# A change to a kernel

A Trainium2 kernel in raw Bass. Each change is traced through the code before it is run; then its result is given, and at the end why.

## The inputs

From the reference program:

~~~python
kernel_name = 'mk_decoder_postln_d1_seqx_r4_29e252'
~~~

The reference program's inputs, by name, type and shape:

~~~text
x: float32 [16, 256, 512]
ctx_2048: float32 [16, 256, 512]
L0_attn_Wq: float32 [512, 512]
L0_attn_bq: float32 [512]
L0_attn_Wk: float32 [512, 512]
L0_attn_bk: float32 [512]
L0_attn_Wv: float32 [512, 512]
L0_attn_bv: float32 [512]
L0_attn_Wo: float32 [512, 512]
L0_attn_bo: float32 [512]
L0_xattn_time_decay: float32 [512]
L0_xattn_time_first: float32 [512]
L0_ffn_W_gate: float32 [16, 512]
L0_ffn_W_qkv: float32 [1536, 512]
~~~

## The kernel

This version passes the check below. Parts that the changes do not touch are left out, as marked.

~~~python
import concourse.bass as bass
from concourse import mybir
from collections import namedtuple
from contextlib import ExitStack
NB, S, D = 16, 256, 512
NH, HD = 16, 32
P = 128
CC = D // P
TT = S // P
NG = 4
HG = NH // NG
VW = 2 * HD
SCALE = float(HD) ** -0.5
# ... lines 14 to 20 stand in the diff
PF_JOBS, PF_X2, PF_Q, PF_K, PF_V = 7, 0, 1, 3, 5
A_JOBS, A_M, A_OT = 8, (0, 1, 3, 5), (2, 4, 6, 7)
A_M_FIRST, A_OT_FIRST = (0, 1, 2, 4), (3, 5, 6, 7)
F_JOBS, F_KT, F_M = 5, 0, (1, 2, 3, 4)
F_LINKS, F_LINK_K3, F_LINK_PICKED = 25, 11, 15
A_LINKS, W_LINKS = 5, 1
TILES = 3 * NG
W_JOBS, W_X1J, W_YJ, W_X2J, W_GATE, W_GATE_T = 7, 0, 2, 4, 5, 6
CONSTS = 2
LAST = NB - 1
Rec = namedtuple("Rec", "max e1 e2 d key ev val y")
def build(nc, x_d, xT_d, ctxT_d, weights_d, gate_d, ch_bias_d, row_bias_d, decay_d, first_d, out_d):
    f32, f32r, bf16 = mybir.dt.float32, mybir.dt.float32r, mybir.dt.bfloat16
    ALU, ACT, AX = mybir.AluOpType, mybir.ActivationFunctionType, mybir.AxisListType
    V, A, T, G = nc.vector, nc.scalar, nc.tensor, nc.gpsimd
    ctx = ExitStack()
    with ctx:
        def sb(name, shape, dt=f32):
            return ctx.enter_context(nc.sbuf_tensor(name, shape, dt))
# ... lines 40 to 45 left out
        def sem(name):
            return ctx.enter_context(nc.semaphore(name))
# ... lines 48 to 53 left out
        HC = CC // 2
        behind = NH * S * 4 * (NG - 1) // NG
        half, longer = HC * S * 4, (HC * (S + 1) * 4 + 31) // 32 * 32
        k_stack, far_max, far_e2, far_d, far_e1, far_key, w_key, w_e1 = overlaid(
            "k_stack_region", NH * S * 4, ("k_stack", [P, NH, S], f32r, 0),
            ("far_max", [P, HC, S + 1], f32, 0), ("far_e2", [P, HC, S + 1], f32, longer),
            ("far_d", [P, HC, S], f32, 2 * longer), ("far_e1", [P, HC, S], f32, 2 * longer + half),
            ("far_key", [P, HC, S], f32, 2 * longer + 2 * half),
# ... lines 62 to 70 left out
        k_hi, far_ev, far_y = overlaid("k_hi_region", CC * S * 4, ("k_hi", [P, CC, S], f32r, 0),
                                       ("far_ev", [P, HC, S], f32, 0), ("far_y", [P, HC, S], f32, half))
# ... lines 73 to 76 left out
        xa = sb("xa", [P, TT, D])
# ... lines 78 to 135 left out
        load_w = [[sem(f"load_w{w}_{c}") for c in range(CC if w < W_O else 1)] for w in range(NW)]
        load_b, x0_hi, x0_lo, gate_split = sem("load_b"), sem("x0_hi"), sem("x0_lo"), sem("gate_split")
        load_c, load_xr, load_xa = sem("load_c"), sem("load_xr"), sem("load_xa")
        load_v = [sem(f"load_v{i}") for i in range(2)]
        load_far = [sem(f"load_far{i}") for i in range(2)]
        w_split_hi, w_split_lo, w_split_late = sem("w_split_hi"), sem("w_split_lo"), sem("w_split_late")
        consts, zero_done = sem("consts"), sem("zero_done")
        xt_hi_ready, xt_ready, xa_ready = sem("xt_hi_ready"), sem("xt_ready"), sem("xa_ready")
        a_job, a_free, f_job, f_free = sem("a_job"), sem("a_free"), sem("f_job"), sem("f_free")
        pa_job, pa_free, pf_job, pf_free = sem("pa_job"), sem("pa_free"), sem("pf_job"), sem("pf_free")
        pa_hi, pf_hi, ot_hi, x2_hi = sem("pa_hi"), sem("pf_hi"), sem("ot_hi"), sem("x2_hi")
        a_sq, a_max, f_sq, f_max = sem("a_sq"), sem("a_max"), sem("f_sq"), sem("f_max")
        a_mhi, f_mhi = sem("a_mhi"), sem("f_mhi")
        a_sk, a_exp, f_sk, f_exp = sem("a_sk"), sem("a_exp"), sem("f_sk"), sem("f_exp")
        a_pv, a_och, f_pv, f_och = sem("a_pv"), sem("a_och"), sem("f_pv"), sem("f_och")
        a_po, a_norm, f_po, f_norm = sem("a_po"), sem("a_norm"), sem("f_po"), sem("f_norm")
        a_stk = [sem(f"a_stk{g}") for g in range(NG)]
        f_stk = [sem(f"f_stk{g}") for g in range(NG)]
        a_mrow = [sem(f"a_mrow{g}") for g in range(NG)]
        f_mrow = [sem(f"f_mrow{g}") for g in range(NG)]
# ... lines 156 to 162 stand in the diff
        g_ready, g_summed = sem("g_ready"), sem("g_summed")
        stored = sem("stored")
        dve_a, dve_w, dve_f, dve_once = sem("dve_a"), sem("dve_w"), sem("dve_f"), sem("dve_once")
        pool_w, pool_once, act_once = sem("pool_w"), sem("pool_once"), sem("act_once")
        pool_ln = [sem(f"pool_ln{n}") for n in range(3)]
        ln_biased = sem("ln_biased")
        def raw(w, c):
            return w_raw[:, w, c, :]
        def first_batch(b):
            return isinstance(b, int) and b == 0
        def max_job(b, g):
            return (A_M_FIRST if first_batch(b) else A_M)[g]
        def out_job(b, g):
            return (A_OT_FIRST if first_batch(b) else A_OT)[g]
        def is_last(b):
            return isinstance(b, int) and b == LAST
        near = Rec(w_max, w_e1, w_e2, w_d, w_key, w_ev, w_val, w_y)
        far = Rec(far_max, far_e1, far_e2, far_d, far_key, far_ev, far_val, far_y)
        def is_far(b, c):
            return is_last(b) and c >= HC
        def rec(b, c):
            return far if is_far(b, c) else near
        def half_bank(b, half):
            return pp if is_last(b) and half == 1 else pw
# ... lines 187 to 196 left out
        def wait(eng, s, value):
            if not isinstance(value, int) or value > 0:
                eng.wait_ge(s, value)
        class Chain:
# ... lines 201 to 205 left out
            def wait(self):
                self.eng.wait_ge(self.s, self.base + self.n)
            def link(self, ins):
                self.mark(ins)
                self.wait()
# ... lines 211 to 216 left out
        def _(sp):
            def load_xr_of(b, stk, count):
                for g in range(NG):
                    wait(sp, stk[g], count)
# ... lines 221 to 224 left out
            def stack_max(b, g, job, s_mhi, s_free, mrow):
                wait(sp, s_mhi, NG * b + g + 1)
                for part in range(2):
                    if part:
                        wait(sp, s_free, job + 1)
# ... lines 230 to 232 left out
            def load_ctx(b, c):
                if is_far(b, c):
                    wait(sp, pa_free, PA_JOBS * (b + 1))
                elif c >= HC:
                    wait(sp, w_den, 2 * (CC * b + c - HC + 1))
                s_load = (load_far if is_far(b, c) else load_v)[c % HC]
                sp.dma_start(rec(b, c).val[:, c % HC, :], ctxT_d[b, P * c:P * (c + 1)]).then_inc(s_load, 16)
            def store(b):
                wait(sp, x3_ready, b + 1)
                sp.dma_start(out_d[b].rearrange("(c p) d -> p c d", p=P), xb[:]).then_inc(stored, 16)
            def q_stacks(b, jobs, job, s_free, groups, s_used, used, stk):
                if jobs is not None:
                    wait(sp, s_free, jobs * b + job + 2)
                for g in groups:
                    if s_used is not None:
                        wait(sp, s_used, used + 3 * (g + 1))
                    for lo, src in ((0, q_hi), (HD, q_hi), (2 * HD, q_lo)):
                        stack(q_stack, lo, src, g, stk[g])
            def k_stacks(b, groups):
                if groups[0] == 0:
                    wait(sp, pa_hi, 4 * b + PA_K + 2)
                if groups[0] == NG - 1:
                    wait(sp, w_ones, b + 1)
                for g in groups:
                    stack(k_stack, 0, k_hi, g, a_stk[g])
                    stack(k_stack, 2 * HD, k_hi, g, a_stk[g])
                    if g == 0:
                        wait(sp, pa_free, PA_JOBS * b + PA_K + 2)
# ... lines 261 to 264 left out
            def load_x(b):
                wait(sp, x2_ready, b)
                sp.dma_start(xa[:], x_d[b].rearrange("(c p) d -> p c d", p=P)).then_inc(load_xa, 16)
# ... lines 268 to 271 left out
            def iteration(t, last=False):
# ... lines 273 to 285 left out
                wait(sp, dve_f, F_LINKS * b + F_LINK_PICKED)
# ... lines 287 to 349 left out
        def _(pe):
            def products(out, lhs, rhs, middle=None, at=CC // 2, each=None):
                for c in range(CC):
                    if each is not None:
                        each(c)
                    if middle is not None and c == at:
# ... lines 356 to 365 left out
            def channels_out(bank, w, pair, middle=None, each=None):
                for i in range(2):
                    if middle is not None and i == 1:
# ... lines 369 to 376 left out
            def scores_sq(b, g, tiles, stk, per, key, s_sq, s_max):
                if tiles[0] == 0:
                    pe.wait_ge(stk[g], per * (b + 1))
                for i in tiles:
# ... lines 381 to 384 left out
                    if i == 0:
                        for k in range(HG):
                            h = HG * g + k
                            T.matmul(out[:, P * k:P * (k + 1)], q_stack[0:3 * HD, h, 0:P], key(h, 0, P, 3 * HD),
                                     start=(k == 0), stop=False, skip_group_check=True)
                        mm = mask(out[:].rearrange("p (h k) -> p h k", h=HG), mask_qk, HG)
                    else:
                        for k in range(2):
                            h = HG * g + 2 * (i - 1) + k
                            T.matmul(out[:, S * k:S * (k + 1)], q_stack[0:3 * HD, h, P:S], key(h, 0, S, 3 * HD),
# ... lines 395 to 397 left out
            def max_transpose(s_max, count, s_before, before, s_job):
                pe.wait_ge(s_max, count)
                wait(pe, s_before, before)
                T.transpose(pt[0:HG * TT, 0:P], neg_max[:].rearrange("p h c -> p (h c)"),
                            ident[:]).then_inc(s_job, 1)
            def scores_sk(b, g, tiles, mrow, key, s_sk, s_exp, shared):
# ... lines 404 to 406 left out
                for i in tiles:
# ... lines 408 to 411 left out
                    if shared:
                        h = HG * g + (2 * i if i < 2 else 0)
                        heads, lo, q = (2, 0, slice(0, S)) if i < 2 else (HG, P, slice(P, S))
                        T.matmul(out[:].rearrange("p (h q) -> p h q", h=heads), key(h, lo, P, rows),
                                 q_stack[0:rows, h:h + heads, q], start=True, stop=False, skip_group_check=True)
                    elif i < 2:
                        for k in range(2):
                            h = HG * g + 2 * i + k
                            T.matmul(out[:, S * k:S * (k + 1)], key(h, 0, P, rows), q_stack[0:rows, h, :],
                                     start=(k == 0), stop=False, skip_group_check=True)
                    else:
                        for k in range(HG):
                            h = HG * g + k
                            T.matmul(out[:, P * k:P * (k + 1)], key(h, P, P, rows), q_stack[0:rows, h, P:S],
# ... lines 426 to 453 left out
            def out_transpose(b, g):
                pe.wait_ge(a_norm, NG * b + g + 1)
                wait(pe, a_free, A_JOBS * b + out_job(b, g))
# ... lines 457 to 459 left out
            def turn_half(bank, src, half):
                for i in range(HC):
                    for c in range(TT):
                        ch = P * (HC * half + i)
                        mm = T.transpose(bank[:, S * i + P * c:S * i + P * (c + 1)], src[:, c, ch:ch + P], ident[:])
                return mm
            def x1_transpose(b, half):
                pe.wait_ge(x1_ready, b + 1)
                if half_bank(b, half) is pw:
                    wait(pe, w_free, W_JOBS * b + W_X1J + half)
                turn_half(half_bank(b, half), xa, half).then_inc(w_job, 1)
            def x2_transpose(b):
                pe.wait_ge(x2_ready, b + 1)
                pe.wait_ge(w_free, W_JOBS * b + W_X2J)
                turn_half(pw, x2_of(b), 0).then_inc(w_job, 1)
                pe.wait_ge(pa_free, values_done(b + 1))
                turn_half(pp, x2_of(b), 1).then_inc(pf_job, 1)
            def y_transpose(b, half):
                pe.wait_ge(w_yr, CC * b + HC * (half + 1))
                pe.wait_ge(w_free, W_JOBS * b + (W_YJ if half_bank(b, half) is pp else W_YJ + half))
                src, bank = rec(b, HC * half).y, half_bank(b, half)
                for c in range(TT):
                    for i in range(HC):
                        at = HC * P * c + P * i
                        mm = T.transpose(bank[:, at:at + P], src[:, i, P * c:P * (c + 1)], ident[:])
                mm.then_inc(w_job, 1)
# ... lines 486 to 492 left out
            def project_a(b, job, middle=None):
# ... lines 494 to 511 left out
                else:
                    if job == PA_Q:
                        pe.wait_ge(xt_ready, b + 1)
                    if job == PA_WO:
                        wait(pe, pf_free, PF_JOBS * b)
# ... lines 517 to 519 left out
                    elif job != PA_WO:
                        wait(pe, pa_free, PA_JOBS * b + job)
# ... lines 522 to 531 left out
            def project_f(b, job, middle=None):
                if job == PF_Q:
                    pe.wait_ge(w_free, W_JOBS * b + W_X2J + 1)
                weight_split(b, W_FQ if job < PF_K else W_FK if job < PF_V else W_FV)
                bank = bank_f(b, job)
                if bank is po and job == PF_Q + 1:
# ... lines 538 to 546 left out
            def key_transpose(b, s_before, before):
                pe.wait_ge(dve_f, F_LINKS * b + F_LINK_K3)
                wait(pe, s_before, before)
# ... lines 550 to 553 left out
            def gate_logits(b):
                pe.wait_ge(w_free, W_JOBS * b + W_GATE)
                products(pw[0:NH, 0:S], lambda c: (gate_hi[:, c, :], gate_lo[:, c, :]), tokens(0, S)).then_inc(w_job, 1)
            def gate_transpose(b):
                pe.wait_ge(w_free, W_JOBS * b + W_GATE_T)
                for c in range(TT):
                    mm = T.transpose(pw[:, P * c:P * (c + 1)], logit_t[:, P * c:P * (c + 1)], ident[:])
                mm.then_inc(w_job, 1)
# ... lines 562 to 569 left out
            def max_a(b, g, s_before=None, before=0):
                if s_before is None:
                    s_before, before = a_free, A_JOBS * b + max_job(b, g)
                max_transpose(a_max, TILES * b + 3 * (g + 1), s_before, before, a_job)
            def max_f(b, g, s_before=None, before=0):
                if s_before is None:
# ... lines 576 to 585 left out
            def iteration(t, last=False):
# ... lines 587 to 592 left out
                y_transpose(b, 1)
                pe.wait_ge(pa_free, values_done(t))
                wait(pe, f_norm, NG * b)
                wait(pe, a_norm, NG * t)
# ... lines 597 to 626 left out
                wait(pe, a_max, TILES * a_done)
# ... lines 628 to 632 left out
                wait(pe, a_exp, TILES * a_done)
# ... lines 634 to 636 left out
                wait(pe, f_free, F_JOBS * b + F_M[0] + 1)
                out_transpose(t, 3)
                sq_f(b, 1, 2)
                wait(pe, a_norm, NG * a_done)
# ... lines 641 to 653 left out
                x1_transpose(t, 0)
# ... lines 655 to 663 left out
                x1_transpose(t, 1)
# ... lines 665 to 671 left out
                wait(pe, f_max, TILES * t)
                wait(pe, a_max, TILES * (t + 1))
                sq_a(t + 1, 0, 0, 1, 2)
                turn_f(b, 3)
                def between():
                    y_transpose(t, 0)
# ... lines 678 to 685 left out
            def opening():
# ... lines 687 to 692 left out
                pe.wait_ge(w_ones, 1)
# ... lines 694 to 708 left out
                    values_a(0, g)
                turn_a(0, NG - 1)
                out_transpose(0, NG - 1)
                project_a(0, PA_WO)
                project_a(0, PA_WO + 1)
                project_a(1, PA_Q)
                x1_transpose(0, 0)
                project_a(1, PA_Q + 1)
                x1_transpose(0, 1)
                project_a(1, PA_K)
                project_a(1, PA_K + 1)
                project_a(1, PA_V)
                pe.wait_ge(a_max, TILES)
                sq_a(1, 0, 0, 1, 2)
                max_a(1, 0)
                pe.wait_ge(a_exp, TILES)
                sk_a(1, 0, 0, 1)
                y_transpose(0, 0)
# ... lines 727 to 737 stand in the diff
                sq_f(b, 3, 2)
                max_f(b, 3)
                values_f(b, 2)
# ... lines 741 to 750 stand in the diff
                gate_logits(b)
                project_f(b, PF_Q + 1)
                gate_transpose(b)
                project_f(b, PF_K)
                project_f(b, PF_K + 1)
                project_f(b, PF_V)
                key_transpose(b, a_free, A_JOBS * NB)
                pe.wait_ge(f_free, F_JOBS * b + F_KT + 1)
                sq_f(b, 0, 0, 1, 2)
                project_f(b, PF_V + 1)
                max_f(b, 0)
                sq_f(b, 1, 0, 1, 2)
                for g in range(NG):
                    sk_f(b, g, 0, 1)
                    if g:
                        turn_f(b, g - 1)
                    if g + 1 < NG:
                        max_f(b, g + 1)
# ... lines 769 to 784 left out
        def _(act):
            def split_hi(w, *chunks):
                for c in chunks or range(CC):
                    act.wait_ge(load_w[w][c if w < W_O else 0], 16)
                    A.activation(w_hi[:, w, c, :], raw(w, c), ACT.Copy).then_inc(w_split_hi, 1)
            def exps(b, g, tiles, s_sk, s_exp):
                for i in tiles:
# ... lines 792 to 797 left out
                    A.activation(dst, sk[n % 2][:], ACT.Exp, scale=SCALE).then_inc(s_exp, 1)
# ... lines 799 to 802 left out
            def value_copy(b, g, s_pv, s_och):
                act.wait_ge(s_pv, NG * b + g + 1)
                A.activation(o_ch[:].rearrange("p h q -> p (h q)"), po[:], ACT.Copy).then_inc(s_och, 1)
# ... lines 806 to 809 left out
            def out_hi(b, g):
# ... lines 811 to 814 left out
                A.activation(k_hi[:, g, :], pt[:, 0:S], ACT.Identity, bias=ch_bias[:, 2, g:g + 1])\
                    .then_inc(ot_hi, 1)
            def row_hi(job, s_job, s_read, read, s_mhi):
                act.wait_ge(s_job, job + 1)
                wait(act, s_read, read)
                A.activation(max_rows[:, 0, :], pt[0:HG * TT, 0:P], ACT.Copy).then_inc(s_mhi, 1)
# ... lines 821 to 824 left out
            def row_hi_f(b, g, s_read=None, read=0):
                if g:
                    s_read, read = f_mrow[g - 1], 32 * (b + 1)
                row_hi(F_JOBS * b + F_M[g], f_job, s_read, read, f_mhi)
            def carry_exps(b, c):
                i = c % HC
                if i == 0:
                    act.wait_ge(w_even, HC * b + c // HC + 1)
                else:
                    act.wait_ge(w_free, W_JOBS * b + W_X1J + c // HC + 1)
                w = rec(b, c)
                A.activation(w.e2[:, i, 1:S + 1], w.d[:, i, :], ACT.Relu, scale=-1.0)
                A.activation(w.e1[:, i, :], w.d[:, i, :], ACT.Relu)
                A.activation(w.d[:, i, :], w.d[:, i, :], ACT.Relu, scale=-1.0, bias=now_cap[:, c:c + 1])\
                    .then_inc(w_relu, 1)
                act.wait_ge(w_relu, CC * b + c + 1)
                A.activation(w.e2[:, i, 1:S + 1], w.e2[:, i, 1:S + 1], ACT.Exp, scale=-1.0).then_inc(w_first, 1)
                A.activation(w.e1[:, i, :], w.e1[:, i, :], ACT.Exp, scale=-1.0).then_inc(w_carry, 1)
# ... lines 843 to 848 stand in the diff
                wait(act, pa_job, PA_JOBS * (b - 1) + PA_WO)
                A.activation(xt_hi[:], x_raw[:], ACT.Copy).then_inc(xt_hi_ready, 1)
            def qk_hi(b, job):
                which, n = (0, job - PA_Q) if job < PA_K else (1, job - PA_K)
                dst = (q_hi, k_hi)[which]
                act.wait_ge(pa_job, PA_JOBS * b + job + 1)
                for i in range(2):
                    c = 2 * n + i
                    e = A.activation(dst[:, c, :], bank_of(b, job)[:, S * i:S * (i + 1)], ACT.Identity,
                                     bias=ch_bias[:, which, c:c + 1])
                e.then_inc(pa_hi, 1)
            def value_out(b, c):
                act.wait_ge(pa_job, PA_JOBS * b + PA_V + c + 1)
                if first_batch(b) and c == 0:
                    act.wait_ge(pa_free, PA_V)
                bank = bank_of(b, PA_V + c)
                A.activation(v_a[:, c, :, 0:HD], bank[:].rearrange("p (h d) -> p h d", h=NH), ACT.Copy)\
                    .then_inc(pa_free, 1)
            def fq_hi(b, n):
                act.wait_ge(pf_job, PF_JOBS * b + PF_Q + n + 1)
                A.activation(q_hi[:, 2 * n:2 * n + 2, :].rearrange("p c t -> p (c t)"), bank_f(b, PF_Q + n)[:], ACT.Copy)\
                    .then_inc(pf_hi, 1)
            def gate_sums(b):
                act.wait_ge(g_ready, b + 1)
                for c in range(TT):
                    e = A.activation(g_exp[:, c, :], logit[:, c, :], ACT.Exp, bias=g_nmax[:, c:c + 1],
                                     accum_out=g_sum[:, c:c + 1])
                e.then_inc(g_summed, 1)
            def third_norm(b):
                act.wait_ge(ln_biased, b + 1)
                x = x2_of(b)
                for c in range(TT):
                    e = A.activation(x[:, c, :], x[:, c, :], ACT.Identity, scale=rstd[:, 2, c:c + 1],
# ... lines 882 to 888 left out
            def iteration(t, last=False):
# ... lines 890 to 916 left out
                exps_f(b, 0, 2)
                if not last:
                    x_split_hi(t + 1)
                out_hi(t, 3)
                copy_f(b, 0)
                row_hi_f(b, 1)
                exps_f(b, 1, 0, 1)
                exps_f(b, 1, 2)
                if last:
                    return
                qk_hi(t + 1, PA_Q)
                copy_f(b, 1)
                row_hi_f(b, 2)
                qk_hi(t + 1, PA_Q + 1)
                carry_exps(t, 0)
                exps_f(b, 2, 0, 1)
                carry_exps(t, 1)
                now_exps(t, 0)
# ... lines 935 to 944 stand in the diff
                copy_f(b, 3)
                carry_exps(t, 3)
# ... lines 947 to 953 stand in the diff
                    act.wait_ge(s_job, count)
                    A.activation(xt_hi[:, HC * half:HC * (half + 1), :].rearrange("p c t -> p (c t)"), bank[:],
                                 ACT.Copy).then_inc(x2_hi, 1)
            def load_weight(w):
                act.dma_start(w_raw[:, w, :, :], weights_d[w].rearrange("c p d -> p c d")).then_inc(load_w[w][0], 16)
            def opening():
                act.wait_ge(load_xr, 16)
                for c in range(CC):
                    A.activation(xt_hi[:, c, :], x_raw[:, c, :], ACT.Copy)\
                        .then_inc(x0_hi if c < CC - 1 else xt_hi_ready, 1)
                split_hi(W_Q)
                act.wait_ge(load_c, 16 * 4)
                split_hi(W_K, 0, 1)
                qk_hi(0, PA_Q)
                split_hi(W_K, 2, 3)
                qk_hi(0, PA_Q + 1)
                split_hi(W_V, 0, 1)
                qk_hi(0, PA_K)
                split_hi(W_V, 2, 3)
                qk_hi(0, PA_K + 1)
                A.activation(gate_hi[:], gate, ACT.Copy).then_inc(gate_split, 1)
                A.activation(decay[:], decay[:], ACT.Exp).then_inc(act_once, 1)
                act.wait_ge(act_once, 1)
                A.activation(decay[:], decay[:], ACT.Copy, scale=-1.0).then_inc(act_once, 1)
# ... lines 978 to 995 left out
                exps_a(0, 2, 2)
                out_hi(0, 1)
                split_hi(W_O, 2, 3)
                copy_a(0, 2)
                load_weight(W_FV)
                exps_a(0, 3, 0, 1)
                exps_a(0, 3, 2)
                out_hi(0, 2)
                copy_a(0, 3)
                x_split_hi(1)
                out_hi(0, 3)
                split_hi(W_FQ)
                split_hi(W_FK)
                qk_hi(1, PA_Q)
                act.wait_ge(dve_once, 3)
                carry_exps(0, 0)
                qk_hi(1, PA_Q + 1)
                carry_exps(0, 1)
# ... lines 1014 to 1019 stand in the diff
                carry_exps(0, 3)
# ... lines 1021 to 1027 stand in the diff
                row_hi_f(b, 2)
                copy_f(b, 1)
                carry_exps(LAST, 0)
                carry_exps(LAST, 1)
                now_exps(LAST, 0)
                exps_f(b, 2, 0, 1)
# ... lines 1034 to 1045 stand in the diff
                third_norm(b)
                act.wait_ge(x3_ready, b + 1)
                act.dma_start(out_d[b].rearrange("(c p) d -> p c d", p=P), xb[:]).then_inc(stored, 16)
                b = LAST
                fq_hi(b, 0)
                fq_hi(b, 1)
                gate_sums(b)
                row_hi_f(b, 0, f_mrow[NG - 1], 32 * b)
                exps_f(b, 0, 0, 1)
                row_hi_f(b, 1)
                exps_f(b, 0, 2)
                copy_f(b, 0)
                exps_f(b, 1, 0, 1)
                row_hi_f(b, 2)
                exps_f(b, 1, 2)
                copy_f(b, 1)
                exps_f(b, 2, 0, 1)
                row_hi_f(b, 3)
                exps_f(b, 2, 2)
# ... lines 1065 to 1076 left out
        def _(dve):
            def split_lo(w, *chunks):
                for c in chunks or range(CC):
                    dve.wait_ge(w_split_hi, CC * w + c + 1)
                    V.tensor_tensor(w_lo[:, w, c, :], raw(w, c), w_hi[:, w, c, :].bitcast(f32),
                                    ALU.subtract).then_inc(w_split_lo, 1)
# ... lines 1083 to 1092 left out
            def rows(b, g, s_mhi, s_free):
                dve.wait_ge(s_mhi, NG * b + g + 1)
                V.tensor_tensor(max_rows[:, 1, :], pt[0:HG * TT, 0:P], max_rows[:, 0, :].bitcast(f32),
                                ALU.subtract).then_inc(s_free, 1)
# ... lines 1097 to 1102 left out
            def rows_f(b, g):
                rows(b, g, f_mhi, f_free)
            def normalise(ch, b, g, s_po, s_norm):
                dve.wait_ge(s_po, NG * b + g + 1)
                o = po[:].rearrange("p (n d) -> p n d", d=VW)
                ch.link(V.reciprocal(o_rec[:], o[:, :, HD]))
                last_op = V.tensor_tensor(o_tok[:].rearrange("p c (h d) -> p (c h) d", h=HG), o[:, :, 0:HD],
                                          o_rec[:].unsqueeze(2).to_broadcast([P, TT * HG, HD]), ALU.mult)
# ... lines 1111 to 1119 left out
            def ln_apply(n, b, src, dst, ready):
                dve.wait_ge(ln_rstd[n], b + 1)
                for c in range(TT):
                    i = V.tensor_scalar(dst[:, c, :], src[:, c, :], meanvar[:, n, c, 0:1], rstd[:, n, c:c + 1],
                                        ALU.subtract, ALU.mult)
                i.then_inc(ready, 1)
            def recurrence_start(b, c):
                i, w = c % HC, rec(b, c)
                k = half_bank(b, c // HC)[:, S * i:S * (i + 1)]
                dve.wait_ge(w_job, W_JOBS * b + W_X1J + c // HC + 1)
                if c >= HC and not is_far(b, c):
                    dve.wait_ge(w_den, 2 * (CC * b + c - HC + 1))
                V.tensor_tensor_scan(w.max[:, i, 1:S + 1], decay[:, c:c + 1].to_broadcast([P, S]), k,
                                     START_MAX, ALU.add, ALU.max).then_inc(w_pp, 1)
                V.memset(w.d[:, i, 0:1], -START_MAX)
                dve.wait_ge(w_pp, CC * b + c + 1)
                delta = V.scalar_tensor_tensor(w.d[:, i, 1:S], k[:, 1:S], decay[:, c:c + 1], w.max[:, i, 1:S],
                                               ALU.subtract, ALU.subtract)
                delta.then_inc(w_free if i == HC - 1 else w_even, 1)
            def sums(b, c):
                i, w = c % HC, rec(b, c)
                dve.wait_ge(w_carry, CC * b + c + 1)
                dve.wait_ge(w_evr, CC * b + c + 1)
                V.tensor_tensor_scan(w.e2[:, i, 1:S + 1], w.e1[:, i, :], w.e2[:, i, 1:S + 1], 0.0,
                                     ALU.mult, ALU.add)
# ... lines 1145 to 1158 stand in the diff
            def second_norm(b):
                if not is_last(b):
                    wait(dve, stored, 16 * b)
                ln_apply(1, b, xa, x2_of(b), x2_ready)
            def x2_split_lo(b, half):
                dve.wait_ge(x2_hi, 2 * b + half + 1)
                part = slice(HC * half, HC * (half + 1))
                bank, s_free = ((pw, w_free), (pp, pf_free))[half]
                V.tensor_tensor(xt_lo[:, part, :].rearrange("p c t -> p (c t)"), bank[:],
                                xt_hi[:, part, :].rearrange("p c t -> p (c t)").bitcast(f32), ALU.subtract)\
                    .then_inc(s_free, 1)
            def qk_lo(b, job):
                which, n = (0, job - PA_Q) if job < PA_K else (1, job - PA_K)
                hi, lo = (q_hi, k_hi)[which], (q_lo, k_lo)[which]
                dve.wait_ge(pa_hi, 4 * b + job + 1)
                for i in range(2):
                    c = 2 * n + i
                    o = V.scalar_tensor_tensor(lo[:, c, :], bank_of(b, job)[:, S * i:S * (i + 1)], ch_bias[:, which, c:c + 1],
                                               hi[:, c, :].bitcast(f32), ALU.add, ALU.subtract)
                o.then_inc(pa_free, 1)
            def fq_lo(b, n):
                dve.wait_ge(pf_hi, 2 * b + n + 1)
                V.tensor_tensor(q_lo[:, 2 * n:2 * n + 2, :].rearrange("p c t -> p (c t)"), bank_f(b, PF_Q + n)[:],
                                q_hi[:, 2 * n:2 * n + 2, :].rearrange("p c t -> p (c t)").bitcast(f32),
                                ALU.subtract).then_inc(pf_free, 1)
            def out_lo(b, g):
                dve.wait_ge(ot_hi, NG * b + g + 1)
                V.scalar_tensor_tensor(k_lo[:, g, :], pt[:, 0:S], ch_bias[:, 2, g:g + 1],
                                       k_hi[:, g, :].bitcast(f32), ALU.add, ALU.subtract).then_inc(a_free, 1)
# ... lines 1188 to 1191 left out
            def first_residual(b, c):
# ... lines 1193 to 1195 left out
                V.tensor_tensor(xa[:, c, :], pp[:], xa[:, c, :], ALU.add).then_inc(pa_free, 1)
            def first_stats(ch, b):
                dve.wait_ge(pa_free, PA_JOBS * (b + 1))
                ln_stats(ch, 0, xa)
            def gate_out(b):
                dve.wait_ge(w_job, W_JOBS * b + W_GATE + 1)
                V.tensor_copy(logit_t[0:NH, :], pw[0:NH, 0:S]).then_inc(w_free, 1)
            def gating(ch, b):
                dve.wait_ge(w_job, W_JOBS * b + W_GATE_T + 1)
                V.tensor_copy(logit[:], pw[:, 0:TT * P].rearrange("p (c h) -> p c h", c=TT)[:, :, 0:NH]).then_inc(w_free, 1)
                dve.wait_ge(w_free, W_JOBS * (b + 1))
                ch.mark(V.tensor_reduce(g_max, logit[:], AX.X, ALU.max))
                V.tensor_reduce(g_nmax, logit[:], AX.X, ALU.max, negate=True).then_inc(g_ready, 1)
                ch.wait()
                ch.link(V.tensor_tensor(g_eq[:], logit[:], g_max.unsqueeze(2).to_broadcast([P, TT, NH]),
                                        ALU.is_equal))
                ch.link(V.tensor_tensor(g_rank[:], g_eq[:], rank[:].unsqueeze(1).to_broadcast([P, TT, NH]),
                                        ALU.mult))
# ... lines 1214 to 1216 left out
            def gate_value(ch, b):
                assert ch.n == F_LINK_K3
                dve.wait_ge(g_summed, b + 1)
                ch.link(V.reciprocal(g_val[:], g_sum[:]))
            def pick(ch, b, job, c, dst):
                dve.wait_ge(pf_job, PF_JOBS * b + job + c + 1)
                V.tensor_tensor(picked, bank_f(b, job + c)[:].rearrange("p (h d) -> p h d", h=NH),
                                g_ind[:, c, :].unsqueeze(2).to_broadcast([P, NH, HD]), ALU.mult).then_inc(pf_free, 1)
                dve.wait_ge(pf_free, PF_JOBS * b + job + c + 1)
                ch.link(V.tensor_reduce(dst[:, c, :], picked.rearrange("p h d -> p d h"), AX.X, ALU.add))
            def pick_key(ch, b, c):
                pick(ch, b, PF_K, c, k_sel)
                ch.link(V.tensor_copy(k3[:, c, 0:3:2, :], k_sel[:, c, :].unsqueeze(1).to_broadcast([P, 2, HD])))
                ch.link(V.tensor_tensor(k3[:, c, 1, :], k_sel[:, c, :], k3[:, c, 0, :].bitcast(f32), ALU.subtract))
            def pick_value(ch, b, c):
                pick(ch, b, PF_V, c, v_sel)
                ch.link(V.tensor_scalar(v_f[:, c, 0:HD], v_sel[:, c, :], g_val[:, c:c + 1], None, ALU.mult))
            def third_residual(ch, b, g):
                normalise(ch, b, g, f_po, f_norm)
                dve.wait_ge(f_norm, NG * b + g + 1)
                cols = slice(P * g, P * (g + 1))
                x = x2_of(b)[:, :, cols]
                ch.link(V.tensor_tensor(x, x, o_tok[:], ALU.add))
            def iteration(t, last=False):
                b = t - 1
                cha = Chain(dve, dve_a, A_LINKS, t)
                chf, chy = Chain(dve, dve_f, F_LINKS, b), Chain(dve, dve_w, W_LINKS, b)
# ... lines 1244 to 1250 left out
                second_norm(b)
# ... lines 1252 to 1262 left out
                gating(chf, b)
# ... lines 1264 to 1266 left out
                pick_key(chf, b, 0)
                normalise_a(cha, t, 2)
                pick_key(chf, b, 1)
# ... lines 1270 to 1272 left out
                assert chf.n == F_LINK_K3
                maxima_f(b, 0)
                gate_value(chf, b)
                pick_value(chf, b, 0)
                rows_f(b, 0)
                normalise_a(cha, t, 3)
                pick_value(chf, b, 1)
                assert chf.n == F_LINK_PICKED + 1
                maxima_f(b, 1)
                out_lo(t, 3)
                rows_f(b, 1)
                first_residual(t, 0)
                third_residual(chf, b, 0)
# ... lines 1286 to 1289 left out
                ln_apply(0, t, xa, xa, x1_ready)
                maxima_f(b, 2, 2)
                if last:
                    return chf
                qk_lo(t + 1, PA_Q)
                recurrence_start(t, 0)
                rows_f(b, 2)
                recurrence_start(t, 1)
                third_residual(chf, b, 1)
# ... lines 1299 to 1304 left out
                rows_f(b, 3)
# ... lines 1306 to 1308 left out
                third_residual(chf, b, 2)
# ... lines 1310 to 1317 left out
                third_residual(chf, b, 3)
                ln_stats(chf, 2, xb)
                chf.close()
# ... lines 1321 to 1330 left out
            V.memset(now_high[:], NOW_HIGH)
            V.memset(minus_one, -1.0)
            V.memset(minus_half, -0.5).then_inc(consts, 1)
            def opening():
                cha = Chain(dve, dve_a, A_LINKS, 0)
                for c in range(CC):
# ... lines 1337 to 1340 left out
                    V.tensor_tensor(xt_lo[:, c, :], x_raw[:, c, :], xt_hi[:, c, :].bitcast(f32), ALU.subtract)\
# ... lines 1342 to 1353 left out
                V.tensor_tensor(gate_lo[:], gate, gate_hi[:].bitcast(f32), ALU.subtract)
                dve.wait_ge(act_once, 2)
                V.tensor_tensor(now_cap[:], first[:], decay[:], ALU.add).then_inc(dve_once, 1)
                dve.wait_ge(dve_once, 2)
                V.tensor_scalar(now_cap[:], now_cap[:], -1.0, NOW_HIGH, ALU.mult, ALU.add).then_inc(dve_once, 1)
# ... lines 1359 to 1382 left out
                ln_apply(0, 0, xa, xa, x1_ready)
# ... lines 1384 to 1386 left out
                qk_lo(1, PA_Q + 1)
                sums(0, 0)
                sums(0, 1)
                recurrence_start(0, 2)
                qk_lo(1, PA_K)
                divide(0, 0)
                qk_lo(1, PA_K + 1)
                divide(0, 1)
                recurrence_start(0, 3)
                sums(0, 2)
                maxima_a(1, 0, 0, 1)
                maxima_a(1, 0, 2)
                rows_a(1, 0)
                sums(0, 3)
                divide(0, 2)
                second_residual(0, 0)
            def ending(chf):
                b = LAST - 1
# ... lines 1405 to 1412 stand in the diff
                sums(LAST, 0)
                sums(LAST, 1)
                maxima_f(b, 3, 0, 1)
                divide(LAST, 0)
                sums(LAST, 2)
                maxima_f(b, 3, 2)
                rows_f(b, 3)
                divide(LAST, 1)
                sums(LAST, 3)
                third_residual(chf, b, 2)
# ... lines 1423 to 1436 stand in the diff
                fq_lo(b, 0)
                gate_out(b)
                fq_lo(b, 1)
                gating(chf, b)
                pick_key(chf, b, 0)
                pick_key(chf, b, 1)
                dve.wait_ge(f_job, F_JOBS * b + F_KT + 1)
                V.tensor_copy(kf_stack[0:3 * HD, :], pt[0:3 * HD, 0:S]).then_inc(f_free, 1)
                maxima_f(b, 0)
                gate_value(chf, b)
                pick_value(chf, b, 0)
                rows_f(b, 0)
                maxima_f(b, 1)
                pick_value(chf, b, 1)
                rows_f(b, 1)
                maxima_f(b, 2)
                third_residual(chf, b, 0)
                rows_f(b, 2)
                maxima_f(b, 3)
                third_residual(chf, b, 1)
                rows_f(b, 3)
                third_residual(chf, b, 2)
                third_residual(chf, b, 3)
                ln_stats(chf, 2, x_last)
                chf.close()
# ... lines 1462 to 1467 left out
        def _(pool):
            def inverse_std(b, n):
                pool.wait_ge(ln_stat[n], b + 1)
                G.tensor_tensor(var_eps[:, n, :], meanvar[:, n, :, 1], eps[:], ALU.add).then_inc(pool_ln[n], 1)
                pool.wait_ge(pool_ln[n], 2 * b + 1 if n == 2 else b + 1)
                G.tensor_tensor(rstd[:, n, :], var_eps[:, n, :], minus_half, ALU.pow).then_inc(ln_rstd[n], 1)
            def third_bias(b):
                G.tensor_tensor(neg_mean, meanvar[:, 2, :, 0], minus_one, ALU.mult).then_inc(pool_ln[2], 1)
                pool.wait_ge(pool_ln[2], 2 * (b + 1))
                pool.wait_ge(ln_rstd[2], b + 1)
                G.tensor_tensor(ln_bias, neg_mean, rstd[:, 2, :], ALU.mult).then_inc(ln_biased, 1)
            def add_bo(b):
                pool.wait_ge(load_xa, 16 * (b + 1))
                for c in range(TT):
                    i = G.tensor_tensor(xa[:, c, :], xa[:, c, :], bo_row[:], ALU.add)
                i.then_inc(xa_ready, 1)
            def x_split_lo(b):
                pool.wait_ge(xt_hi_ready, b + 1)
                G.tensor_tensor(xt_lo[:], x_raw[:], xt_hi[:].bitcast(f32), ALU.subtract).then_inc(xt_ready, 1)
            now, after = slice(1, S + 1), slice(0, S)
            def weighted(b, c):
                i, w = c % HC, rec(b, c)
                if c >= HC and not is_far(b, c):
                    pool.wait_ge(w_yr, CC * b + c - HC + 1)
                pool.wait_ge(w_first, CC * b + c + 1)
                if is_far(b, c):
                    pool.wait_ge(load_far[i], 16)
                else:
                    pool.wait_ge(load_v[i], 16 * (HC * b + c // HC + 1))
                G.tensor_tensor(w.ev[:, i, :], w.e2[:, i, now], w.val[:, i, :], ALU.mult).then_inc(w_evr, 1)
            def products(b, c):
                i, w = c % HC, rec(b, c)
                ch = Chain(pool, pool_w, CC, b)
                ch.n = c
                pool.wait_ge(w_scan, CC * b + c + 1)
                pool.wait_ge(w_now, CC * b + c + 1)
                G.tensor_tensor(w.key[:, i, :], w.e2[:, i, after], w.d[:, i, :], ALU.add).then_inc(w_den, 1)
                ch.mark(G.tensor_tensor(w.ev[:, i, :], w.d[:, i, :], w.val[:, i, :], ALU.mult))
                ch.wait()
                G.tensor_tensor(w.ev[:, i, :], w.max[:, i, after], w.ev[:, i, :], ALU.add).then_inc(w_den, 1)
# ... lines 1508 to 1517 stand in the diff
                G.memset(k_stack[3 * HD:3 * HD + 2, NH - HG:, :].bitcast(f32), 1.0).then_inc(w_ones, 1)
                pool.wait_ge(w_ones, b + 2)
            G.memset(ident[:], 0.0).then_inc(zero_done, 1)
            G.memset(mask_qk[:], 0.0).then_inc(zero_done, 1)
            G.memset(mask_kq[:], 0.0).then_inc(zero_done, 1)
            G.iota(rank[:], pattern=[[-1, NH]], base=NH, channel_multiplier=0,
                   allow_small_or_imprecise_dtypes=True).then_inc(zero_done, 1)
            pool.wait_ge(zero_done, 4)
            G.affine_select(out=ident[:], in_=ident[:], compare_op=ALU.not_equal, fill=1.0, base=0,
                            pattern=[[-1, P]], channel_multiplier=1).then_inc(pool_once, 1)
            G.affine_select(out=mask_qk[:], in_=mask_qk[:], compare_op=ALU.is_ge, fill=MASKED, base=0,
                            pattern=[[-1, P]], channel_multiplier=1).then_inc(pool_once, 1)
            G.affine_select(out=mask_kq[:], in_=mask_kq[:], compare_op=ALU.is_ge, fill=MASKED, base=0,
                            pattern=[[1, P]], channel_multiplier=-1).then_inc(pool_once, 1)
            pool.wait_ge(pool_once, 3)
            G.tensor_copy(ident_b[:], ident[:]).then_inc(consts, 1)
            pool.wait_ge(consts, CONSTS)
            G.memset(k_stack[3 * HD:3 * HD + 2, :, :].bitcast(f32), 1.0).then_inc(w_ones, 1)
            pool.wait_ge(w_ones, 1)
            def split_lo(w):
                for c in range(CC):
                    pool.wait_ge(w_split_hi, CC * w + c + 1)
                    G.tensor_tensor(w_lo[:, w, c, :], raw(w, c), w_hi[:, w, c, :].bitcast(f32),
                                    ALU.subtract).then_inc(w_split_late, 1)
# ... lines 1542 to 1630 left out
~~~

## The check

Each version is built for the chip and then run in the instruction-level simulator with its race detector on. The run must end, and the outputs must be finite and agree with the reference within bounds. A version can fail by a data race, a semaphore race, a deadlock, NaN or inf, wrong values, a read of memory that it has not written, or a refusal by the build. The simulator fills memory that was never written with NaN and refuses most reads of bytes that still belong to an earlier tile.

## Change 1, to the kernel above

~~~diff
--- before.py
+++ after.py
@@ -14,7 +14,7 @@
 EPS = 1e-5
 MASKED = -1e30
 START_MAX = -1e38
-NOW_HIGH = 60.0
+NOW_HIGH = 40.0
 W_Q, W_K, W_V, W_O, W_FQ, W_FK, W_FV = range(7)
 NW = 7
 PA_JOBS, PA_Q, PA_K, PA_V, PA_WO = 8, 0, 2, 4, 6
@@ -156,7 +156,7 @@
         w_job, w_free = sem("w_job"), sem("w_free")
         w_pp, w_even, w_relu = sem("w_pp"), sem("w_even"), sem("w_relu")
         w_carry, w_first, w_now, w_evr, w_scan = sem("w_carry"), sem("w_first"), sem("w_now"), sem("w_evr"), sem("w_scan")
-        w_den, w_rec, w_yr, w_ones = sem("w_den"), sem("w_rec"), sem("w_yr"), sem("w_ones")
+        w_den, w_rec, w_yr, w_ones, w_log, w_inv, w_raw_y = sem("w_den"), sem("w_rec"), sem("w_yr"), sem("w_ones"), sem("w_log"), sem("w_inv"), sem("w_raw_y")
         ln_stat = [sem(f"ln_stat{n}") for n in range(3)]
         ln_rstd = [sem(f"ln_rstd{n}") for n in range(3)]
         x1_ready, x2_ready, x3_ready = sem("x1_ready"), sem("x2_ready"), sem("x3_ready")
@@ -727,11 +727,11 @@
             def ending():
                 b = LAST - 1
                 sq_f(b, 2, 2)
+                x1_transpose(LAST, 0)
                 max_f(b, 2)
+                x1_transpose(LAST, 1)
                 values_f(b, 1)
                 turn_f(b, 1)
-                x1_transpose(LAST, 0)
-                x1_transpose(LAST, 1)
                 sk_f(b, 2, 0, 1)
                 sq_f(b, 3, 0, 1)
                 sk_f(b, 2, 2)
@@ -741,10 +741,10 @@
                 turn_f(b, 2)
                 sk_f(b, 3, 0, 1)
                 sk_f(b, 3, 2)
+                y_transpose(LAST, 0)
                 values_f(b, 3)
+                y_transpose(LAST, 1)
                 turn_f(b, 3)
-                y_transpose(LAST, 0)
-                y_transpose(LAST, 1)
                 b = LAST
                 x2_transpose(b)
                 project_f(b, PF_Q)
@@ -843,6 +843,13 @@
             def now_exps(b, c):
                 d = rec(b, c).d[:, c % HC, :]
                 A.activation(d, d, ACT.Exp, scale=-1.0, bias=now_high[:, 0:1]).then_inc(w_now, 1)
+            def inverse(b, c):
+                w, i = rec(b, c), c % HC
+                act.wait_ge(w_den, 2 * (CC * b + c) + 1)
+                wait(act, w_job, W_JOBS * b + W_YJ + 1 if c >= HC and w is near else W_JOBS * (b - 1) + W_YJ + 2)
+                A.activation(w.y[:, i, :], w.key[:, i, :], ACT.Ln).then_inc(w_log, 1)
+                act.wait_ge(w_log, CC * b + c + 1)
+                A.activation(w.y[:, i, :], w.y[:, i, :], ACT.Exp, scale=-1.0).then_inc(w_inv, 1)
             def x_split_hi(b):
                 act.wait_ge(load_xr, 16 * (b + 1))
                 wait(act, pf_job, PF_JOBS * (b - 1))
@@ -935,10 +942,12 @@
                 exps_f(b, 2, 2)
                 now_exps(t, 1)
                 qk_hi(t + 1, PA_K)
+                inverse(t, 0)
                 copy_f(b, 2)
                 row_hi_f(b, 3)
                 qk_hi(t + 1, PA_K + 1)
                 exps_f(b, 3, 0, 1)
+                inverse(t, 1)
                 exps_f(b, 3, 2)
                 carry_exps(t, 2)
                 now_exps(t, 2)
@@ -947,7 +956,9 @@
                 now_exps(t, 3)
                 row_hi_a(t + 1, 0, f_mrow[NG - 1], 32 * t)
                 value_out(t + 1, 0)
+                inverse(t, 2)
                 exps_a(t + 1, 0, 0, 1)
+                inverse(t, 3)
             def x2_split_hi(b):
                 for half, s_job, count, bank in ((0, w_job, W_JOBS * b + W_X2J + 1, pw),
                                                  (1, pf_job, PF_JOBS * b + PF_X2 + 1, pp)):
@@ -1014,6 +1025,8 @@
                 now_exps(0, 0)
                 now_exps(0, 1)
                 qk_hi(1, PA_K)
+                inverse(0, 0)
+                inverse(0, 1)
                 carry_exps(0, 2)
                 now_exps(0, 2)
                 qk_hi(1, PA_K + 1)
@@ -1021,7 +1034,9 @@
                 now_exps(0, 3)
                 value_out(1, 0)
                 row_hi_a(1, 0, a_mrow[NG - 1], 32)
+                inverse(0, 2)
                 exps_a(1, 0, 0, 1)
+                inverse(0, 3)
                 split_hi(W_FV)
             def ending():
                 b = LAST - 1
@@ -1034,12 +1049,16 @@
                 carry_exps(LAST, 2)
                 now_exps(LAST, 1)
                 exps_f(b, 2, 2)
+                inverse(LAST, 0)
                 carry_exps(LAST, 3)
                 now_exps(LAST, 2)
+                inverse(LAST, 1)
                 row_hi_f(b, 3)
                 copy_f(b, 2)
                 now_exps(LAST, 3)
+                inverse(LAST, 2)
                 exps_f(b, 3, 0, 1)
+                inverse(LAST, 3)
                 exps_f(b, 3, 2)
                 copy_f(b, 3)
                 x2_split_hi(LAST)
@@ -1145,14 +1164,18 @@
                 V.tensor_tensor_scan(w.max[:, i, 1:S + 1], w.e1[:, i, :], w.ev[:, i, :], 0.0,
                                      ALU.mult, ALU.add).then_inc(w_scan, 1)
             def divide(b, c):
-                dve.wait_ge(w_den, 2 * (CC * b + c) + 1)
-                key = rec(b, c).key[:, c % HC, :]
-                V.reciprocal(key, key).then_inc(w_rec, 1)
+                w, i = rec(b, c), c % HC
+                dve.wait_ge(w_inv, CC * b + c + 1)
+                V.tensor_tensor(w.key[:, i, :], w.key[:, i, :], w.y[:, i, :], ALU.mult).then_inc(w_rec, 1)
+                dve.wait_ge(w_rec, CC * b + c + 1)
+                dve.wait_ge(w_raw_y, CC * b + c + 1)
+                V.scalar_tensor_tensor(w.y[:, i, :], w.key[:, i, :], 2.0, w.ev[:, i, :], ALU.subtract, ALU.mult)\
+                    .then_inc(w_yr, 1)
             def second_residual(b, half):
                 dve.wait_ge(w_job, W_JOBS * b + W_YJ + half + 1)
                 cols = slice(HC * P * half, HC * P * (half + 1))
-                V.tensor_tensor(xa[:, :, cols], half_bank(b, half)[:].rearrange("p (c d) -> p c d", c=TT), xa[:, :, cols],
-                                ALU.add).then_inc(w_free, 1)
+                V.tensor_tensor(xa[:, :, cols], xa[:, :, cols], half_bank(b, half)[:].rearrange("p (c d) -> p c d", c=TT),
+                                ALU.subtract).then_inc(w_free, 1)
             def second_stats(ch, b):
                 dve.wait_ge(w_free, W_JOBS * b + W_YJ + 2)
                 ln_stats(ch, 1, xa)
@@ -1405,8 +1428,8 @@
                 V.memset(far.max[:, :, 0:1], 0.0)
                 V.memset(far.e2[:, :, 0:1], 0.0)
                 recurrence_start(LAST, 0)
+                rows_f(b, 2)
                 recurrence_start(LAST, 1)
-                rows_f(b, 2)
                 recurrence_start(LAST, 2)
                 recurrence_start(LAST, 3)
                 third_residual(chf, b, 1)
@@ -1423,14 +1446,14 @@
                 divide(LAST, 2)
                 divide(LAST, 3)
                 second_residual(LAST, 0)
-                third_residual(chf, b, 3)
                 second_residual(LAST, 1)
                 chy = Chain(dve, dve_w, W_LINKS, LAST)
                 second_stats(chy, LAST)
                 chy.close()
+                third_residual(chf, b, 3)
+                second_norm(LAST)
                 ln_stats(chf, 2, xb)
                 chf.close()
-                second_norm(LAST)
                 b, chf = LAST, Chain(dve, dve_f, F_LINKS, LAST)
                 x2_split_lo(b, 0)
                 x2_split_lo(b, 1)
@@ -1508,10 +1531,9 @@
             def quotient(b, c):
                 i = c % HC
                 pool.wait_ge(w_den, 2 * (CC * b + c + 1))
-                pool.wait_ge(w_rec, CC * b + c + 1)
+                pool.wait_ge(w_inv, CC * b + c + 1)
                 w = rec(b, c)
-                wait(pool, w_job, W_JOBS * b + W_YJ + 1 if c >= HC and w is near else W_JOBS * (b - 1) + W_YJ + 2)
-                G.tensor_tensor(w.y[:, i, :], w.ev[:, i, :], w.key[:, i, :], ALU.mult).then_inc(w_yr, 1)
+                G.tensor_tensor(w.ev[:, i, :], w.ev[:, i, :], w.y[:, i, :], ALU.mult).then_inc(w_raw_y, 1)
             def ones_back(b):
                 pool.wait_ge(w_yr, CC * (b + 1))
                 G.tensor_tensor(spare_pool[0:1, :], eps[0:1, 0:1], eps[0:1, 0:1], ALU.add)
~~~

### Trace

1. The diff in order.
- `NOW_HIGH` 60 to 40: feeds `now_high`, `now_cap`.
- Semaphores `w_log`, `w_inv`, `w_raw_y` are added.
- PE `ending`: `x1_transpose(LAST, 0/1)` (banks `pw`, `pp`) and `y_transpose(LAST, 0/1)` move earlier.
- ACT: new `inverse(b, c)` reads `w.key`, writes `w.y` (Ln, then Exp); calls in iteration, opening and ending.
- DVE: `divide` now writes `w.key` and `w.y`, reads `w.ev`, and increments `w_rec`, `w_yr`.
- DVE: `second_residual` becomes `xa` minus bank.
- DVE `ending`: `rows_f(b, 2)` moves up, `third_residual(chf, b, 3)` moves down, `second_norm(LAST)` moves before `ln_stats(chf, 2, xb)`.
- Pool: `quotient` overwrites `w.ev`, loses its `w_job` wait, and increments `w_raw_y`.

2. Arithmetic. With key K, `w.y` becomes r = exp(-ln K). Pool makes ev = N·r. DVE makes key = K·r, then `(key - 2.0) * ev` = -(2 - K·r)·N·r. That is one Newton step with a negative sign. `second_residual` computes `xa` - bank, with `xa` as in0, so the sign is restored. An error e in r leaves about e squared, so table error is harmless.

3. Range. `now_cap` is -(first + decay) + 40. The Relu and the `now_exps` Exp together give exp(min(40, d + first + decay)). At position 0, d = 1e38 gives Relu 0 and exp(40), about 2.4e17, with `e2` 0 before it. Later, the shifted sum e2 contains a term of 1, so K lies from about 1 to 2.4e17. Ln sees neither zero nor an infinity, and r is at least 4e-18. Does the lower cap bias the result? Where it acts, the current term outweighs the at most 256-sized history by about 1e15. At position 0 the same factor cancels. Values stay right.

4. Operands. The ACT ops are SBUF to SBUF. `scalar_tensor_tensor` takes two SBUF tensors and an immediate. `second_residual` has one PSUM input only. The Pool touches SBUF only. The printed semaphores number about 125 with the three new ones, below the 256 on the core, of which some are reserved.

5. Who writes and reads `w.y`, chunk 0 of batch 0? ACT waits `w_den` 1, the `w_job` value is 7·(-1)+2+2 = -3, so skipped. Ln increments `w_log`; ACT waits 1; Exp increments `w_inv`. DVE waits `w_inv` 1 and reads y; Pool waits `w_den` 2 and `w_inv` 1, reads y, writes ev, increments `w_raw_y`. DVE waits `w_rec` 1 and `w_raw_y` 1, then overwrites y. Both readers are finished by then. For chunk 2, same slot, ACT waits `w_job` 3, `y_transpose(0, 0)` complete. For batch 5, chunk 0, it waits 28+4 = 32, `y_transpose(4, 1)` complete. The Pool's dropped wait now lives on the engine that first writes y.

6. `w.ev` now has one more DVE reader, in `divide`. Could `weighted(b, 2)` overwrite it? It waits `w_yr` 4b+1, which `divide(b, 0)` increments after its ev read. Across batches, `weighted(t, 0)` has no `w_yr` wait of its own. It waits `w_first`, behind `carry_exps(t, 0)`, behind `w_even` from `recurrence_start(t, 0)`, behind `w_job` of `x1_transpose(t, 0)`. PE issued that after `y_transpose(b, 1)`, whose `pe.wait_ge(w_yr, CC * b + 4)` covers all divides of batch b. Ordered. `w.key` follows the same path, and `ones_back` waits `w_yr` 4(b+1) before `k_stack` is restored.

7. Far chunks: `far_y` lies over `k_hi`. `inverse(LAST, 2)` waits `w_den` 125, which follows Pool, DVE scans, `x1_transpose` and `x1_ready`; that follows the projection that read `k_hi`. No overlap.

8. Cycle test in `opening`. ACT waits in `inverse(0, 1)` for `w_den` 3; that needs `sums(0, 1)`, which DVE issues after `qk_lo(1, PA_Q + 1)`, already fed. DVE `qk_lo(1, PA_K)` needs `qk_hi(1, PA_K)`, placed before the inverses. `inverse(0, 2)` waits `y_transpose(0, 0)`. PE reaches it after `sk_a(1, 0, 0, 1)`, two tiles with both buffers free after `a_exp` 12, needing only `rows_a(1, 0)` and the max row. DVE reaches that after `sums(0, 2)`, before `divide(0, 2)`. `divide(0, 1)` gives `w_yr` 2 before it. No cycle. Pool's call order is left out; `weighted(0, 2)` needing `w_yr` 1 already forces `quotient(0, 0)` ahead of it.

9. Cycle test in the loop. `inverse(t, 0)` precedes `row_hi_f(b, 3)`, so `sums(t, 0)` must precede `rows_f(b, 3)` on DVE. Lines 1299 to 1304 are left out there; six lines precede `rows_f(b, 3)`, and opening and ending both put the sums early. Nothing printed contradicts it.

10. `ending`, PE. `x1_transpose(LAST, 0)` needs `x1_ready` 16, produced before `maxima_f(b, 2, 2)`. Bank `pp` has no own wait, but `x1_ready` follows both `first_residual` reads. `y_transpose(LAST, 0)` needs `w_yr` 62, `divide(LAST, 1)`, which follows `rows_f(b, 3)`. That needs `max_f(b, 3)`, issued earlier. PE's `sk_f(b, 3, 2)` needs an exp behind `inverse(LAST, 2)`, hence `sums(LAST, 2)`, which DVE issues before `rows_f(b, 3)`. `inverse(LAST, 3)` needs `sums(LAST, 3)`, after `divide(LAST, 1)` and needing no later PE work. `y_transpose(LAST, 1)` needs `divide(LAST, 3)`, preceded by `third_residual(chf, b, 2)`, fed by `turn_f(b, 2)` already issued. It closes.

11. `ending`, DVE. `rows_f(b, 2)` after `recurrence_start(LAST, 0)` needs `max_f(b, 2)`, issued right after the first transpose. `third_residual(chf, b, 3)` now follows the second residuals, matching `turn_f(b, 3)` after the transposes. The order of links on `chf` is unchanged. `second_norm(LAST)` waits `ln_rstd[1]` before `ln_stats(chf, 2, xb)`: this hangs only if Pool takes `inverse_std(b, 2)` first. Pool's ending is left out; the old DVE order produced stat 1 before stat 2, so the natural order serves.

12. The riskiest new access is DVE's read of `w.ev` against Pool's next `weighted`; `pool.wait_ge(w_yr, CC * b + c - HC + 1)` and PE's `w_yr` wait close it. Residual risk lies in queue orders in unprinted lines. The forecast is a pass.

Verdict before the run: it passes the check (chance of passing: 80 in 100).

### Result

The version passed the check.

## Why change 1 passed

A near version failed with a data race:

~~~text
RaceCondition: Single-core race (core 0)
WRITE(w_e1_58) without proper synchronization with prior op READ(w_e1_58) which is Pool instruction #36, but this WRITE is only synchronized with Pool instructions through #33.
Prior Instruction I-6052 :  PL TensorTensor wait:S[w_inv]>=1 out=[dt.float32@w_ev_set:[[512, 128], [1, 256]]] in=[dt.float32@w_ev_set:[[512, 128], [1, 256]], dt.float32@w_e1_58_set:[[512, 128], [1, 256]]] op=AluOpType.mult  update:S[w_raw_y]++1
Current Instruction I-3749 : ACT Activation out=[dt.float32@w_e1_58_set:[[512, 128], [1, 256]]] in=[dt.float32@w_d_set:[[512, 128], [1, 256]], 0, 1, 0] func=ActivationFunctionType.Relu 
~~~

From that version to this one (the hunks that bear on the fault; one other is left out):

~~~diff
--- before.py
+++ after.py
@@ -846,9 +846,9 @@
             def inverse(b, c):
                 w, i = rec(b, c), c % HC
-                act.wait_ge(w_scan, CC * b + c + 1)
                 act.wait_ge(w_den, 2 * (CC * b + c) + 1)
-                A.activation(w.e1[:, i, :], w.key[:, i, :], ACT.Ln).then_inc(w_log, 1)
+                wait(act, w_job, W_JOBS * b + W_YJ + 1 if c >= HC and w is near else W_JOBS * (b - 1) + W_YJ + 2)
+                A.activation(w.y[:, i, :], w.key[:, i, :], ACT.Ln).then_inc(w_log, 1)
                 act.wait_ge(w_log, CC * b + c + 1)
-                A.activation(w.e1[:, i, :], w.e1[:, i, :], ACT.Exp, scale=-1.0).then_inc(w_inv, 1)
+                A.activation(w.y[:, i, :], w.y[:, i, :], ACT.Exp, scale=-1.0).then_inc(w_inv, 1)
             def x_split_hi(b):
                 act.wait_ge(load_xr, 16 * (b + 1))
@@ -1167,8 +1167,7 @@
                 w, i = rec(b, c), c % HC
                 dve.wait_ge(w_inv, CC * b + c + 1)
-                V.tensor_tensor(w.key[:, i, :], w.key[:, i, :], w.e1[:, i, :], ALU.mult).then_inc(w_rec, 1)
+                V.tensor_tensor(w.key[:, i, :], w.key[:, i, :], w.y[:, i, :], ALU.mult).then_inc(w_rec, 1)
                 dve.wait_ge(w_rec, CC * b + c + 1)
                 dve.wait_ge(w_raw_y, CC * b + c + 1)
-                wait(dve, w_job, W_JOBS * b + W_YJ + 1 if c >= HC and w is near else W_JOBS * (b - 1) + W_YJ + 2)
                 V.scalar_tensor_tensor(w.y[:, i, :], w.key[:, i, :], 2.0, w.ev[:, i, :], ALU.subtract, ALU.mult)\
                     .then_inc(w_yr, 1)
@@ -1535,5 +1534,5 @@
                 pool.wait_ge(w_inv, CC * b + c + 1)
                 w = rec(b, c)
-                G.tensor_tensor(w.ev[:, i, :], w.ev[:, i, :], w.e1[:, i, :], ALU.mult).then_inc(w_raw_y, 1)
+                G.tensor_tensor(w.ev[:, i, :], w.ev[:, i, :], w.y[:, i, :], ALU.mult).then_inc(w_raw_y, 1)
             def ones_back(b):
                 pool.wait_ge(w_yr, CC * (b + 1))
~~~

The weak place is the reciprocal buffer. ACT writes r with Ln and Exp, Pool reads it in `quotient`, and DVE reads it in `divide`, so its next writer must wait for both. Here r is in `w.y`. `divide` overwrites it only after `dve.wait_ge(w_raw_y, CC * b + c + 1)`, and its own read is covered by the `w_rec` wait. The next `inverse` on that slot waits on `w_job`. PE's `y_transpose` raises that only after `w_yr`, which follows `w_raw_y`.

The near version kept r in `w.e1`. The message pairs the Pool multiply that waits `w_inv` >= 1, which is `quotient(0, 0)`, with ACT's Relu into `w_e1_58`, likely `carry_exps(0, 2)`. That call waits `w_even` 2, from `recurrence_start(0, 2)`. DVE got there through `w_den` 2 and Pool's `products`, which come before `quotient`. In the message the write is ordered only through Pool #33, and the read is #36. In the passing version the only readers of `w.e1` are ACT's own Exp in `carry_exps` and the DVE scans, and `w_scan` then `w_den` covers the scans.

The deciding rule comes from the message and the code: an overwrite must be ordered after each engine's last read. The simulator pass settles nothing about the chip.

The trace in hindsight. The forecast was right. Step 5 decided it: it lists both readers of `w.y` and the `w_rec` and `w_raw_y` waits before the overwrite, then the `w_job` wait for the next chunk. Step 6 does the same for `w.ev`. Step 9 rested on left-out DVE lines before `rows_f(b, 3)` and did not test `inverse(t, 2)` against `y_transpose(t, 0)`. Step 11 rested on Pool's left-out ending, and step 8 partly on Pool's call order. The pass settles those for the simulator: no deadlock. Step 12 ranked the `w.ev` read riskiest, while the near run broke on the buffer that holds r.

To carry over. When a change puts a new intermediate in an existing buffer that several engines read, trace that buffer's next writer and check that its wait covers the last read on every reading engine, not an earlier instruction of the same engine.
